# A change to a kernel

A Trainium2 kernel in raw Bass. Each change is traced through the code before it is run; then its result is given, and at the end why.

## The inputs

From the reference program:

~~~python
kernel_name = 'mk_gnn_preln_d1_gnn_r32_fc3a4d'
_drawn_inputs = setup_inputs
def setup_inputs(seed: int=0):
    np.random.seed(seed)
    _w = jnp.asarray
    def _rec_inputs():
        import jax
        import jax.numpy as jnp
        _gk = jax.random.key(seed)
        x = -0.0003713 + 1 * jax.random.normal(jax.random.fold_in(_gk, 1), (50000, 256), jnp.float32)
        src = jax.random.randint(jax.random.fold_in(_gk, 2), (25000,), 0, 50000, jnp.int32)
        dst = jax.random.randint(jax.random.fold_in(_gk, 3), (25000,), 0, 50000, jnp.int32)
        _o = jnp.argsort(dst, stable=True)
        src = src[_o]
        dst = dst[_o]
        edge_attr_64 = 0.000189758 + 1.00013 * jax.random.normal(jax.random.fold_in(_gk, 11), (25000, 64), jnp.float32)
        return (x, src, dst, edge_attr_64)
    x, src, dst, edge_attr_64 = _rec_inputs()
    def _L0_gnn_setup():
        import jax, jax.numpy as jnp
        import numpy as np
        N_NODES = 50000
        N_EDGES = 25000
        NODE_DIM = 256
        EDGE_DIM = 64
        HIDDEN = 512
        OUT_DIM = 256
        key = jax.random.key(seed)
        ks = jax.random.split(key, 6)
        node_features = jax.random.normal(ks[0], (N_NODES, NODE_DIM), dtype=jnp.float32)
        edge_index = jax.random.randint(ks[1], (2, N_EDGES), 0, N_NODES, dtype=jnp.int64)
        edge_features = jax.random.normal(ks[2], (N_EDGES, EDGE_DIM), dtype=jnp.float32)
        in_dim = EDGE_DIM + NODE_DIM
        W1 = jax.random.normal(ks[3], (in_dim, HIDDEN), dtype=jnp.float32) * (1.0 / np.sqrt(in_dim))
        b1 = jnp.zeros((HIDDEN,), dtype=jnp.float32)
        W2 = jax.random.normal(ks[4], (HIDDEN, OUT_DIM), dtype=jnp.float32) * (1.0 / np.sqrt(HIDDEN))
        b2 = jnp.zeros((OUT_DIM,), dtype=jnp.float32)
        return {'node_features': node_features, 'edge_index': edge_index, 'edge_features': edge_features, 'W1': W1, 'b1': b1, 'W2': W2, 'b2': b2}
    _L0_gnn_all = _L0_gnn_setup()
    _L0_gnn_in = {k: v for k, v in _L0_gnn_all.items() if k in ('W1', 'b1', 'W2', 'b2')}
    del _L0_gnn_all
    return {'x': x, 'src': src, 'dst': dst, 'edge_attr_64': edge_attr_64, 'L0_gnn_W1': _L0_gnn_in['W1'], 'L0_gnn_b1': _L0_gnn_in['b1'], 'L0_gnn_W2': _L0_gnn_in['W2'], 'L0_gnn_b2': _L0_gnn_in['b2']}
def setup_inputs(seed=0):
    import zlib
    import numpy as np
    out = dict(_drawn_inputs(seed))
    spreads = {'L0_gnn_b1': (0.0, 0.1), 'L0_gnn_b2': (0.0, 0.1)}
    factors = {}
    for name, (base, spread) in spreads.items():
        noise = np.random.default_rng([zlib.crc32(name.encode()), seed]).standard_normal(out[name].shape)
        drawn = base * np.exp(spread * noise) if base else spread * noise
        out[name] = jnp.asarray(drawn.astype(out[name].dtype))
    for name, factor in factors.items():
        out[name] = (out[name] * factor).astype(out[name].dtype)
    return out
~~~

## The kernel

This version passes the check below. Parts that the changes do not touch are left out, as marked.

~~~python
from contextlib import ExitStack
import concourse.bass as bass
from concourse import mybir
ALU = mybir.AluOpType
ACT = mybir.ActivationFunctionType
AX_X = mybir.AxisListType.X
F32 = mybir.dt.float32
F32R = mybir.dt.float32r
BF16 = mybir.dt.bfloat16
I32 = mybir.dt.int32
U32 = mybir.dt.uint32
P = 128
SUB = 4
TILE = SUB * P
EPS = 1e-5
def past(eng, sem, value):
    if not isinstance(value, int) or value > 0:
        eng.wait_ge(sem, value)
def build(nc, x, src, dst, edge_attr, w1, b1, w2, b2, out):
    N, D = x.shape
    E, DE = edge_attr.shape
    H = w1.shape[1]
    CD, CH = D // P, H // P
    assert w1.shape[0] == DE + D and w2.shape == (H, D) and 2 * DE == P and CD == 2 and CH == 4
    QP = 32
    QN = P // QP
    QF = D // QN
    MOVED = 16 * QN
    assert QF == CD * QP
    TILES = -(-N // TILE)
# ... lines 31 to 34 left out
    EP, GR = 125, 20
    ER_ = E // EP
    GP = ER_ // GR
    assert EP * GP * GR == E
    KS = SUB + 1
    CAP = E - P
    HALO = P
    EVEN = EP // 16 * 16
    WIDE = ER_ + 2 * HALO
# ... lines 44 to 47 left out
    with ExitStack() as ctx:
        def sb(name, shape, dt=F32):
            return ctx.enter_context(nc.sbuf_tensor(name, shape, dt))
        def ps(name, shape, dt=F32):
            return ctx.enter_context(nc.psum_tensor(name, shape, dt))
        def sem(name):
            return ctx.enter_context(nc.semaphore(name))
# ... lines 55 to 57 left out
        base = sb("base", [P, TILES, SUB])
        half = sb("half", [P, SUB])
        eps = sb("eps", [P, SUB])
        ones_bf = sb("ones_bf", [P, 1], BF16)
        ones_f = sb("ones_f", [P, 1])
# ... lines 63 to 92 stand in the diff
        X = [sb(f"X{b}", [P, SUB, D]) for b in range(2)]
        XB = [sb(f"XB{b}", [P, SUB, D]) for b in range(2)]
        O = [sb(f"O{b}", [P, SUB, D]) for b in range(2)]
        HN = [sb(f"HN{b}", [P, SUB, D]) for b in range(2)]
        HQ = [sb(f"HQ{b}", [P, SUB * QN, QF]) for b in range(2)]
        stats = [sb(f"stats{b}", [P, SUB, 6]) for b in range(2)]
        mv = [sb(f"mv{b}", [P, SUB, 2]) for b in range(2)]
        veps = [sb(f"veps{b}", [P, SUB]) for b in range(2)]
        negm = [sb(f"negm{b}", [P, SUB]) for b in range(2)]
        rstd = [sb(f"rstd{b}", [P, SUB]) for b in range(2)]
# ... lines 103 to 108 stand in the diff
        OH = [sb(f"OH{b}", [P, SUB, P], F32R) for b in range(2)]
        HT = sb("HT", [P, CD, TILE])
        HT_hi = [sb(f"HT_hi{b}", [P, CD, TILE], F32R) for b in range(2)]
        HT_lo = [sb(f"HT_lo{b}", [P, CD, TILE], F32R) for b in range(2)]
# ... lines 113 to 133 left out
        g_means_dram = nc.dram_tensor("g_means_dram", (N, DE), F32).ap()
        g_tab_dram = nc.dram_tensor("g_tab_dram", (N, 2), F32).ap()
        table_dram = nc.dram_tensor("table_dram", (E, 2), F32).ap()
        PA = ps("PA", [P, TILE])
        PS = ps("PS", [P, 2, 256])
        P1 = [ps(f"P1{i}", [P, TILE]) for i in range(4)]
        P2 = [ps(f"P2{i}", [P, 2 * D]) for i in range(2)]
        def bank(m):
            return P1[(m + 2) % CH]
        def out_bank(j):
            return (P2 + P1)[j]
        def nodes(t):
# ... lines 146 to 151 stand in the diff
        s_w = [sem(f"s_w{i}") for i in range(4)]
        s_b2 = sem("s_b2")
        s_dst = sem("s_dst")
        s_wide = sem("s_wide")
        s_dstw = sem("s_dstw")
# ... lines 157 to 175 stand in the diff
        s_rest = sem("s_rest")
        s_win = [sem(f"s_win{b}") for b in range(2)]
        s_xb = sem("s_xb")
        s_stats = sem("s_stats")
        s_mv = sem("s_mv")
        s_pool = sem("s_pool")
# ... lines 182 to 187 stand in the diff
        s_oh = sem("s_oh")
        s_sum = sem("s_sum")
        s_hq = [sem(f"s_hq{b}") for b in range(2)]
        s_th = sem("s_th")
        s_hhi = sem("s_hhi")
# ... lines 193 to 222 left out
        def into_quadrants(eng, b):
            for q in range(QN):
                eng.dma_start(HQ[b][q * QP:(q + 1) * QP, :, :],
                              HN[b][:, :, q * QF:(q + 1) * QF]).then_inc(s_hq[b], 16)
# ... lines 227 to 234 stand in the diff
                if isinstance(t, int) and t == TILES - 1:
                    sp.dma_start(X[b][0:PART, FULL, :], x[N - PART:N, :]).then_inc(s_rest, 16)
                    sp.wait_ge(s_rest, 16)
                    sp.dma_start(X[b][:, 0:FULL, :],
# ... lines 239 to 245 stand in the diff
                                                                     max_val=most)
                return values
            def load_windows(t, b):
                if isinstance(t, int):
                    past(sp, s_es, t - 1)
                    past(sp, s_rel, t - 1)
                where = start_i[0:1, t * KS:t * KS + SUB] if isinstance(t, int) else start_i[0:1, bass.ds(t * KS, SUB)]
                with sp.If(flag[0] == 0):
                    s = starts(where, CAP)
                    for k in range(SUB):
                        sp.dma_start(ER[b][:, k, :], edge_attr[bass.ds(s[k], P), :]).then_inc(s_win[b], 16)
                        sp.dma_start(DT[b][:, k, :], table_dram[bass.ds(s[k], P), :]).then_inc(s_win[b], 16)
                with sp.Else():
                    s = starts(where, N - P)
                    for k in range(SUB):
# ... lines 261 to 266 stand in the diff
                if isinstance(t, int) and t == TILES - 1:
                    sp.wait_ge(s_fin, SUB * t + FULL)
# ... lines 269 to 271 left out
                    sp.dma_start(out[N - PART:N, :], O[b][0:PART, FULL, :]).then_inc(s_out[b], 16)
                else:
# ... lines 274 to 302 stand in the diff
            sp.wait_ge(s_wide, 2)
            for first, n in ((0, EVEN), (EVEN, EP - 1 - EVEN)):
                after = bass.AP(dst.tensor, dst.offset + (first + 1) * ER_, [[ER_, n], [1, HALO]])
                sp.dma_start(dst_w[first:first + n, HALO + ER_:WIDE], after).then_inc(s_dstw, 16)
            for first, n in ((1, EVEN), (1 + EVEN, EP - 1 - EVEN)):
                ahead_of = bass.AP(dst.tensor, dst.offset + first * ER_ - HALO, [[ER_, n], [1, HALO]])
                sp.dma_start(dst_w[first:first + n, 0:HALO], ahead_of).then_inc(s_dstw, 16)
            sp.wait_ge(s_x[0], 16)
# ... lines 311 to 331 stand in the diff
            move(3, 1)
            store(1, 1)
            with sp.Fori(1, TILES // 2 - 2) as i:
                for h in range(2):
                    load_x(2 * i + (h + 3), (h + 3) % 2)
                    load_windows(2 * i + (h + 3), (h + 3) % 2)
# ... lines 338 to 346 left out
            sp.wait_ge(s_out[0], 16 * (TILES // 2))
            sp.wait_ge(s_out[1], 16 * (TILES // 2 + 1))
        @block.gpsimd
        def _(pool):
            def norm(t, b):
                pool.wait_ge(s_mv, SUB * t + SUB)
                past(pool, s_ln, SUB * (t - 1))
                pool.tensor_tensor(veps[b][:], mv[b][:, :, 1], eps[:], ALU.add).then_inc(s_pool, 1)
                pool.tensor_scalar(negm[b][:], mv[b][:, :, 0], -1.0, None, ALU.mult).then_inc(s_pool, 1)
                pool.wait_ge(s_pool, 3 * t + 2)
                pool.tensor_tensor(rstd[b][:], veps[b][:], half[:], ALU.pow).then_inc(s_pool, 1)
                pool.wait_ge(s_pool, 3 * t + 3)
# ... lines 359 to 366 stand in the diff
                pool.tensor_tensor(E_both[b][:, :, 1, :], ES[b][:], E_both[b][:, :, 0, :], ALU.subtract).then_inc(s_elo, 1)
# ... lines 368 to 374 stand in the diff
            pool.memset(ones_bf[:], 1.0).then_inc(s_const, 1)
            pool.memset(ones_f[:], 1.0).then_inc(s_const, 1)
# ... lines 377 to 409 stand in the diff
            with pool.If(flag != 0):
                zero = below[:, 0:GP // 2, :].rearrange("p a b -> p (a b)").bitcast(F32)
                width = zero.shape[1]
                pool.wait_ge(s_found, 1)
# ... lines 414 to 416 left out
                total = (N + EP) * (DE + 1)
                per = total // EP
                assert per * EP == total
                rows = flat.rearrange("(p r) -> p r", p=EP)
                pieces = [(a, min(a + width, per)) for a in range(0, per, width)]
                for a, z in pieces:
                    pool.dma_start(rows[:, a:z], zero[:, 0:z - a]).then_inc(s_gclear, 16)
# ... lines 424 to 431 left out
                with pool.Fori(0, SLOTS) as i:
# ... lines 433 to 436 left out
                    pool.indirect_dma_start(g_old[:], None, g_sums_dram[:, :],
                                            bass.IndirectOffsetOnAxis(ap=g_dst[:].bitcast(U32), axis=0)).then_inc(s_gold, 16)
# ... lines 439 to 444 left out
                with pool.Fori(0, BLOCKS) as i:
                    pool.dma_start(g_blk[:], g_sums_dram[bass.ds(i * (EP * NQ), EP * NQ), :]
                                   .rearrange("(p q) d -> p q d", p=EP)).then_inc(s_gn, 16)
                    pool.wait_ge(s_gnv, 3 * i + 3)
# ... lines 449 to 459 stand in the diff
            pool.tensor_tensor(w2_both[:, :, 1, :], w2_raw[:], w2_both[:, :, 0, :], ALU.subtract).then_inc(s_wlo, 1)
            norm(2, 0)
# ... lines 462 to 467 stand in the diff
            pool.wait_ge(s_oh, 3 * SUB)
            residual_in(2, 0)
# ... lines 470 to 481 left out
        def _(act):
            act.dma_start(X[0][:], x[0:TILE, :].rearrange("(j p) d -> p j d", p=P)).then_inc(s_x[0], 16)
            for q in range(QN):
                act.dma_start(w1_raw[q * QP:(q + 1) * QP, :, :],
                              w1[DE + q * QF:DE + (q + 1) * QF, :].rearrange("(c f) h -> f c h", f=QP)).then_inc(s_w[0], 16)
            act.dma_start(b2_row[:], b2.rearrange("(o d) -> o d", o=1).to_broadcast([P, D])).then_inc(s_b2, 16)
            def layernorm(t, b, js=range(SUB)):
# ... lines 489 to 495 stand in the diff
                    act.activation(into, rows, ACT.Relu, bias=shift[b][:, j:j + 1],
                                   scale=rstd[b][:, j:j + 1]).then_inc(s_ln, 1)
            def edges_high(t, b):
                act.wait_ge(s_es, t + 1)
                past(act, s_sum, t - 1)
                act.activation(E_both[b][:, :, 0, :], ES[b][:], ACT.Copy).then_inc(s_ehi, 1)
            def transposed_high(t, b):
                past(act, s_l1, CH * (t - 1))
                for c in range(CD):
                    act.wait_ge(s_th, 2 * t + c + 1)
                    act.activation(HT_hi[b][:, c, :], turned(t, c), ACT.Copy).then_inc(s_hhi, 1)
            def means_high(t):
                past(act, s_l1, CH * t)
                act.wait_ge(s_sum, t + 1)
                act.activation(QB[0:DE, :], PA[0:DE, :], ACT.Copy).then_inc(s_qhi, 1)
                act.wait_ge(s_qhi, 2 * t + 1)
                act.activation(QA[0:DE, :], QB[0:DE, :], ACT.Copy).then_inc(s_qhi, 1)
            def hidden_high(t):
                for m in range(CH):
                    act.wait_ge(s_l1, CH * t + m + 1)
# ... lines 516 to 538 stand in the diff
            means_high(1)
            edges_high(2, 0)
            hidden_high(1)
            transposed_high(2, 0)
            means_high(2)
# ... lines 544 to 555 left out
            hidden_high(TILES - 1)
        @block.vector
        def _(dve):
            def stat(t, b, js):
                if js[0] == 0:
# ... lines 561 to 571 stand in the diff
                if not isinstance(t, int):
                    ends(t, b)
                for j in range(SUB):
                    dve.bn_aggr(mv[b][:, j, :], stats[b][:, j, :]).then_inc(s_mv, 1)
            dve.memset(dst_w[0:1, 0:HALO], -1).then_inc(s_wide, 1)
            dve.memset(dst_w[96:EP, HALO + ER_:WIDE], 1 << 20).then_inc(s_wide, 1)
            dve.memset(QB[DE:P, :].bitcast(F32), 1.0).then_inc(s_ones, 1)
            dve.wait_ge(s_dst, 32)
            dve.tensor_copy(lasts[:], dst_w[:, HALO:HALO + ER_].rearrange("p (g r) -> p g r", r=GR)[:, :, GR - 1]).then_inc(s_srch, 1)
            dve.wait_ge(s_srch, 1)
            dve.wait_ge(s_const, 1)
# ... lines 583 to 610 stand in the diff
                    dve.wait_ge(s_hq[b], moved(t, b))
                dve.transpose(HT[:, c, :].rearrange("p (j n k) -> p k j n", j=SUB, k=QN),
                              HQ[b][:, :, c * QP:(c + 1) * QP].rearrange("p (k j) f -> p k j f", k=QN)).then_inc(s_th, 1)
            def transposed_low(t, b):
                for c in range(CD):
                    dve.wait_ge(s_hhi, 2 * t + c + 1)
                    if c == 0:
                        past(dve, s_l1, CH * (t - 1))
                    dve.tensor_tensor(HT_lo[b][:, c, :], turned(t, c), HT_hi[b][:, c, :], ALU.subtract).then_inc(s_hlo, 1)
            def means_low(t):
                dve.wait_ge(s_qhi, 2 * t + 1)
                dve.tensor_tensor(QA[DE:P, :], PA[0:DE, :], QB[0:DE, :], ALU.subtract).then_inc(s_qpart, 1)
                dve.wait_ge(s_qpart, t + 1)
                dve.tensor_tensor(QA[DE:P, 0:P], PA[DE:P, 0:P], QA[DE:P, 0:P], ALU.add).then_inc(s_qlo, 1)
# ... lines 625 to 629 left out
            def residual(t, b, j):
                dve.wait_ge(s_l2, SUB * t + j + 1)
                if j == 0:
                    dve.wait_ge(s_xb, t + 1)
                    past(dve, s_out[b], 16 * (t // 2) if isinstance(t, int) else 8 * t - 8 * b)
                some = slice(0, min(P, nodes(t).stop - j * P))
                dve.tensor_tensor(XB[b][some, j, :], out_bank(j)[some, D:2 * D], XB[b][some, j, :],
                                  ALU.add).then_inc(s_half, 1)
                dve.wait_ge(s_half, SUB * t + j + 1)
                dve.tensor_tensor(O[b][some, j, :], out_bank(j)[some, 0:D], XB[b][some, j, :], ALU.add).then_inc(s_fin, 1)
            def step(t, b, later=True, latest=True):
# ... lines 641 to 660 left out
                for j in groups(t)[1:]:
                    residual(t, b, j)
            dve.wait_ge(s_const, 6)
            dve.wait_ge(s_alike, 1)
            dve.tensor_tensor_scan(ahead[:, 0:HALO + ER_], alike[:, 0:HALO + ER_], alike[:, 0:HALO + ER_], 0.0,
                                   ALU.mult, ALU.add).then_inc(s_runs, 1)
# ... lines 667 to 683 stand in the diff
                    dve.wait_ge(s_gin, 32 * i + 32)
                    dve.tensor_copy(g_dstf[:], g_dst[:]).then_inc(s_gv, 1)
                    dve.wait_ge(s_gv, 9 * i + 1)
                    dve.tensor_scalar(g_row[:], iota_row[0:EP, 0:EP], 0.0, g_dstf[:], ALU.mult, ALU.add).then_inc(s_gv, 1)
                    dve.wait_ge(s_gp, 2 * i + 1)
                    dve.tensor_scalar(g_same[:], PA[0:EP, 0:EP], g_dstf[:], None, ALU.is_equal).then_inc(s_gv, 1)
                    dve.tensor_scalar(g_earlier[:], iota_row[0:EP, 0:EP], part_id[0:EP, :], None, ALU.is_lt).then_inc(s_gv, 1)
                    dve.wait_ge(s_gv, 9 * i + 4)
                    dve.tensor_tensor(g_earlier[:], g_earlier[:], g_same[:], ALU.mult).then_inc(s_gv, 1)
                    dve.wait_ge(s_gv, 9 * i + 5)
                    dve.tensor_reduce(g_count[:], g_earlier[:], AX_X, ALU.max).then_inc(s_gv, 1)
                    dve.scalar_tensor_tensor(out=g_move[:], in0=part_id[0:EP, :], scalar=float(N), in1=g_dstf[:],
                                             op0=ALU.add, op1=ALU.subtract).then_inc(s_gv, 1)
                    dve.wait_ge(s_gv, 9 * i + 7)
                    dve.scalar_tensor_tensor(out=g_idx[:], in0=g_move[:], scalar=g_count[:], in1=g_dstf[:],
                                             op0=ALU.mult, op1=ALU.add).then_inc(s_gv, 1)
                    dve.wait_ge(s_gold, 16 * i + 16)
                    dve.wait_ge(s_gp, 2 * i + 2)
                    dve.tensor_tensor(g_new[:], g_old[:], PS[0:EP, 0, 0:DE + 1], ALU.add).then_inc(s_gv, 1)
                with dve.Fori(0, BLOCKS) as i:
                    dve.wait_ge(s_gn, 16 * i + 16)
                    dve.tensor_scalar(g_cnt[:], g_blk[:, :, DE:DE + 1], 1.0, None, ALU.max).then_inc(s_gnv, 1)
                    dve.wait_ge(s_gnv, 3 * i + 1)
                    dve.reciprocal(g_rcp[:], g_cnt[:]).then_inc(s_gnv, 1)
# ... lines 708 to 713 stand in the diff
                for j in range(SUB):
# ... lines 715 to 727 stand in the diff
            onehot(1, 1)
            means_low(1)
            for j in range(SUB):
                residual(0, 0, j)
            ends(2, 0)
# ... lines 733 to 736 left out
            aggregate(3, 1)
            hidden_low(1, CH - 1)
            transpose(2, 0, 0)
            transpose(2, 0, 1)
            transposed_low(2, 0)
# ... lines 742 to 749 stand in the diff
                    step(2 * i + h, h)
            step(TILES - 2, 0, latest=False)
            step(TILES - 1, 1, later=False, latest=False)
        @block.tensor
        def _(pe):
            found = PS[:].rearrange("p a b -> p (a b)")
            pe.wait_ge(s_const, 3)
            for g in range(GP):
                pe.wait_ge(s_below, g + 1)
# ... lines 759 to 766 stand in the diff
                past(pe, s_qhi, 2 * t)
                past(pe, s_qlo, t)
                pe.matmul(PA[:, 0:P], E_both[b][:, 0, :, :].rearrange("p a d -> p (a d)"), OH[b][:, 0, :],
                          start=True, stop=True)
                for k in groups(t)[1:]:
                    cols = slice(k * P, (k + 1) * P)
                    pe.matmul(PA[0:DE, cols], E_both[b][:, k, 0, :], OH[b][:, k, :], start=(k == 1), stop=False)
                    last = pe.matmul(PA[0:DE, cols], E_both[b][:, k, 1, :], OH[b][:, k, :], start=False,
                                     stop=(k == groups(t)[-1]))
                last.then_inc(s_sum, 1)
            def layer1_nodes(t, b, m):
# ... lines 778 to 781 left out
                cols = slice(m * P, (m + 1) * P)
# ... lines 783 to 786 left out
            def layer1_means(t, m):
# ... lines 788 to 790 left out
                cols = slice(m * P, (m + 1) * P)
                pe.matmul(bank(m)[:, nodes(t)], wa_hi[:, cols], QA[:, nodes(t)], start=False, stop=False)
                pe.matmul(bank(m)[:, nodes(t)], wb_lo[:, cols], QB[:, nodes(t)], start=False, stop=True).then_inc(s_l1, 1)
            def layer2(t):
                for j, ms in ((0, (0, 1, 2)), (1, (0, 1, 2)), (0, (3,)), (1, (3,)), (2, (0, 1, 2, 3)), (3, (0, 1, 2, 3))):
                    if j not in groups(t):
                        continue
                    rows = slice(j * P, min((j + 1) * P, nodes(t).stop))
# ... lines 799 to 810 left out
            def step(t, b, later=True):
                for m in range(CH):
# ... lines 813 to 815 left out
                    if m == 1 and later and not (isinstance(t, int) and t < 2):
                        edge_means(t + 1, 1 - b)
                if isinstance(t, int) and t == 0:
# ... lines 819 to 826 stand in the diff
                    pe.wait_ge(s_ln, SUB * t + j + 1)
                    for c in range(CD):
                        last = pe.transpose(P2[c][:, j * P:(j + 1) * P], HN[t][:, j, c * P:(c + 1) * P], ident[:])
# ... lines 830 to 858 stand in the diff
                for h in range(2):
                    step(2 * i + h, h)
            step(TILES - 2, 0)
            step(TILES - 1, 1, later=False)
# ... lines 863 to 879 left out
~~~

## The check

Each version is built for the chip and then run in the instruction-level simulator with its race detector on. The run must end, and the outputs must be finite and agree with the reference within bounds. A version can fail by a data race, a semaphore race, a deadlock, NaN or inf, wrong values, a read of memory that it has not written, or a refusal by the build. The simulator fills memory that was never written with NaN and refuses most reads of bytes that still belong to an earlier tile. The race detector takes semaphore waits and drains, with what follows from them, as order. Queue order serves between TensorE's matmuls and transposes, except in the row-tile case below; on another engine it does not order a compute instruction's write after an earlier compute instruction's read, whatever the distance. It also counts as data races, when nothing orders them, two engines on one PSUM bank and 32-partition quadrant, reads included; two matmuls from different row tiles of one tiling mode into one bank and quadrant; and two Pool instructions in which different Q7 cores both read or both write the same 16 partitions, the cores being counted from each operand's start partition. A wait on an engine's compute instruction covers its earlier compute instructions. Most reads of SBUF or PSUM bytes last written under another tensor's name are refused, padding included.

## Change 1, to the kernel above

~~~diff
--- before.py
+++ after.py
@@ -63,30 +63,28 @@
         b2_row = sb("b2_row", [P, D])
         w1_raw = sb("w1_raw", [P, CD, H])
         wa_raw = sb("wa_raw", [P, H])
-        b1_raw = sb("b1_raw", [P, H])
+        ab_raw = sb("ab_raw", [P, H])
         w2_raw = sb("w2_raw", [P, CH, D])
         w1_hi = sb("w1_hi", [P, CD, H], F32R)
         w1_lo = sb("w1_lo", [P, CD, H], F32R)
         wa_hi = sb("wa_hi", [P, H], F32R)
         wb_lo = sb("wb_lo", [P, H], F32R)
-        b1_hi = sb("b1_hi", [P, H], F32R)
+        ab_hi = sb("ab_hi", [P, H], F32R)
         w2_both = sb("w2_both", [P, CH, 2, D], F32R)
         dst_w = sb("dst_w", [EP, WIDE], I32)
+        dst_f = sb("dst_f", [EP, WIDE])
         alike = sb("alike", [EP, WIDE])
         ahead = sb("ahead", [EP, WIDE])
         behind = sb("behind", [EP, WIDE])
-        total = sb("total", [EP, ER_])
         table = sb("table", [EP, ER_, 2])
         lasts = sb("lasts", [EP, GP])
         thresholds = sb("thresholds", [EP, TILES, KS])
         below = sb("below", [EP, GP, KS * TILES], BF16)
-        dst_f = sb("dst_f", [EP, WIDE])
         rise = sb("rise", [EP, WIDE - 1])
         least = sb("least", [EP, 1])
         fall = sb("fall", [EP, 1])
-        start_f = sb("start_f", [1, KS * TILES])
         start_i = sb("start_i", [1, KS * TILES], I32)
-        end_f = sb("end_f", [1, TILES, SUB])
+        rank_f = sb("rank_f", [1, KS * TILES])
         reach = sb("reach", [1, TILES, SUB])
         longest = sb("longest", [1, 1])
         flag_i = sb("flag_i", [1, 1], I32)
@@ -103,6 +101,7 @@
         shift = [sb(f"shift{b}", [P, SUB]) for b in range(2)]
         ER = [sb(f"ER{b}", [P, SUB, DE]) for b in range(2)]
         DT = [sb(f"DT{b}", [P, SUB, 2]) for b in range(2)]
+        share = [sb(f"share{b}", [P, SUB]) for b in range(2)]
         rel = [sb(f"rel{b}", [P, SUB]) for b in range(2)]
         ES = [sb(f"ES{b}", [P, SUB, DE]) for b in range(2)]
         E_both = [sb(f"E_both{b}", [P, SUB, 2, DE], F32R) for b in range(2)]
@@ -146,6 +145,10 @@
             return slice(0, LAST if isinstance(t, int) and t == TILES - 1 else TILE)
         def groups(t):
             return range(GROUPS if isinstance(t, int) and t == TILES - 1 else SUB)
+        def rows_of(t, b):
+            if isinstance(t, int) and t == 2:
+                return HQ[1][:].rearrange("p (j q) f -> p j (q f)", j=SUB)
+            return X[b][:]
         def turned(t, c):
             return P2[c][:] if isinstance(t, int) and t < 2 else HT[:, c, :]
         s_const = sem("s_const")
@@ -157,19 +160,21 @@
         s_alike = sem("s_alike")
         s_rise = sem("s_rise")
         s_ones = sem("s_ones")
+        s_turned = sem("s_turned")
         s_target = sem("s_target")
         s_runs = sem("s_runs")
         s_table = sem("s_table")
         s_tabled = sem("s_tabled")
+        s_again = sem("s_again")
         s_whi = sem("s_whi")
         s_wlo = sem("s_wlo")
         s_wblo = sem("s_wblo")
         s_below = sem("s_below")
         s_fall = sem("s_fall")
         s_fallen = sem("s_fallen")
+        s_ranks = sem("s_ranks")
         s_found = sem("s_found")
         s_srch = sem("s_srch")
-        s_first = sem("s_first")
         s_starti = sem("s_starti")
         s_start = sem("s_start")
         s_x = [sem(f"s_x{b}") for b in range(2)]
@@ -182,6 +187,7 @@
         s_norm = sem("s_norm")
         s_ln = sem("s_ln")
         s_rel = sem("s_rel")
+        s_share = sem("s_share")
         s_ehi = sem("s_ehi")
         s_es = sem("s_es")
         s_elo = sem("s_elo")
@@ -227,8 +233,9 @@
         @block.sync
         def _(sp):
             def load_x(t, b):
-                past(sp, s_ln, SUB * (t - 1))
-                past(sp, s_xb, t - 1)
+                if not (isinstance(t, int) and t == 2):
+                    past(sp, s_ln, SUB * (t - 1))
+                    past(sp, s_xb, t - 1)
                 if not isinstance(t, int):
                     past(sp, s_es, t - 1)
                     past(sp, s_rel, t - 1)
@@ -239,7 +246,7 @@
                                  x[t * TILE:N - PART, :].rearrange("(j p) d -> p j d", p=P)).then_inc(s_x[b], 16)
                 else:
                     rows = x[t * TILE:(t + 1) * TILE, :] if isinstance(t, int) else x[bass.ds(t * TILE, TILE), :]
-                    sp.dma_start(X[b][:], rows.rearrange("(j p) d -> p j d", p=P)).then_inc(s_x[b], 16)
+                    sp.dma_start(rows_of(t, b), rows.rearrange("(j p) d -> p j d", p=P)).then_inc(s_x[b], 16)
             flag = []
             def starts(where, most):
                 _, values = nc.values_load_multi_w_load_instructions(where, engines=[mybir.EngineType.SP], min_val=0,
@@ -261,6 +268,8 @@
                         sp.dma_start(ER[b][:, k, :], g_means_dram[bass.ds(s[k], P), :]).then_inc(s_win[b], 16)
                         sp.dma_start(DT[b][:, k, :], g_tab_dram[bass.ds(s[k], P), :]).then_inc(s_win[b], 16)
             def move(t, b):
+                if isinstance(t, int) and t == 3:
+                    sp.wait_ge(s_xb, 3)
                 sp.wait_ge(s_ln, SUB * t + SUB)
                 into_quadrants(sp, b)
             def store(t, b):
@@ -274,29 +283,30 @@
                     sp.wait_ge(s_fin, SUB * t + SUB)
                     rows = out[t * TILE:(t + 1) * TILE, :] if isinstance(t, int) else out[bass.ds(t * TILE, TILE), :]
                     sp.dma_start(rows.rearrange("(j p) d -> p j d", p=P), O[b][:]).then_inc(s_out[b], 16)
-            def search_windows(b):
-                with sp.If(flag[0] == 0):
-                    s = starts(start_i[0:1, 0:SUB], CAP)
-                    for k in range(SUB):
-                        sp.dma_start(ER[b][:, k, :], edge_attr[bass.ds(s[k], P), :]).then_inc(s_win[b], 16)
-                    sp.wait_ge(s_target, 2)
-                    sp.wait_ge(s_table, 1)
-                    into = table_dram.rearrange("(p r) o -> p r o", p=EP)
-                    for rows in (slice(0, EVEN), slice(EVEN, EP)):
-                        sp.dma_start(into[rows, :, :], table[rows, :, :]).then_inc(s_tabled, 16)
-                    load_x(2, 0)
-                    sp.wait_ge(s_tabled, 32)
-                    for k in range(SUB):
-                        sp.dma_start(DT[b][:, k, :], table_dram[bass.ds(s[k], P), :]).then_inc(s_win[b], 16)
-                with sp.Else():
-                    load_x(2, 0)
+            def first_windows(b):
+                s = starts(start_i[0:1, 0:SUB], CAP)
+                for k in (0, 1):
+                    sp.dma_start(ER[b][:, k, :], edge_attr[bass.ds(s[k], P), :]).then_inc(s_win[b], 16)
+                sp.wait_ge(s_target, 1)
+                sp.wait_ge(s_table, 1)
+                into = table_dram.rearrange("(p r) o -> p r o", p=EP)
+                for rows in (slice(0, EVEN), slice(EVEN, EP)):
+                    sp.dma_start(into[rows, :, :], table[rows, :, :]).then_inc(s_tabled, 16)
+                for k in (2, 3):
+                    sp.dma_start(ER[b][:, k, :], edge_attr[bass.ds(s[k], P), :]).then_inc(s_win[b], 16)
+                sp.wait_ge(s_tabled, 32)
+                for k in range(SUB):
+                    sp.dma_start(DT[b][:, k, :], table_dram[bass.ds(s[k], P), :]).then_inc(s_win[b], 16)
+            def first_again(b):
+                with sp.If(flag[0] != 0):
+                    sp.wait_ge(s_win[b], 128)
                     sp.wait_ge(s_gout, 16 * BLOCKS)
                     sp.wait_ge(s_gid, 16)
                     sp.wait_ge(s_gst, 1)
                     s = starts(start_i[0:1, 0:SUB], N - P)
                     for k in range(SUB):
-                        sp.dma_start(ER[b][:, k, :], g_means_dram[bass.ds(s[k], P), :]).then_inc(s_win[b], 16)
-                        sp.dma_start(DT[b][:, k, :], g_tab_dram[bass.ds(s[k], P), :]).then_inc(s_win[b], 16)
+                        sp.dma_start(ER[b][:, k, :], g_means_dram[bass.ds(s[k], P), :]).then_inc(s_again, 16)
+                        sp.dma_start(DT[b][:, k, :], g_tab_dram[bass.ds(s[k], P), :]).then_inc(s_again, 16)
             for rows in (slice(0, EVEN), slice(EVEN, EP)):
                 sp.dma_start(dst_w[rows, HALO:HALO + ER_],
                              dst.rearrange("(p r) -> p r", p=EP)[rows, :]).then_inc(s_dst, 16)
@@ -311,21 +321,24 @@
             for a in range(2):
                 sp.dma_start(wa_raw[a * DE:(a + 1) * DE, :], w1[0:DE, :]).then_inc(s_w[1], 16)
             sp.wait_ge(s_const, 7)
+            sp.dma_start(ab_raw[0:DE, :], w1[0:DE, :]).then_inc(s_w[2], 16)
             for p in (64, 96):
-                sp.dma_start(b1_raw[p:p + 1, :], b1.rearrange("(o h) -> o h", o=1)).then_inc(s_w[2], 16)
+                sp.dma_start(ab_raw[p:p + 1, :], b1.rearrange("(o h) -> o h", o=1)).then_inc(s_w[2], 16)
             load_x(1, 1)
             for a in range(2):
                 sp.dma_start(w2_raw[:, 2 * a:2 * a + 2, :],
                              w2[2 * a * P:2 * (a + 1) * P, :].rearrange("(c p) d -> p c d", p=P)).then_inc(s_w[3], 16)
+            load_x(2, 0)
             sp.wait_ge(s_starti, 1)
+            first_windows(0)
             sp.wait_ge(s_start, 1)
             flag.append(sp.value_load(flag_i[0:1, 0:1], min_val=0, max_val=1 << 20))
-            search_windows(0)
+            first_again(0)
             load_windows(1, 1)
             load_windows(2, 0)
+            load_windows(3, 1)
+            load_x(3, 1)
             move(2, 0)
-            load_x(3, 1)
-            load_windows(3, 1)
             store(0, 0)
             load_windows(4, 0)
             load_x(4, 0)
@@ -359,8 +372,9 @@
                 pool.tensor_tensor(shift[b][:], negm[b][:], rstd[b][:], ALU.mult).then_inc(s_norm, 1)
             def edges_scaled(t, b):
                 pool.wait_ge(s_win[b], 128 * (t // 2 + 1) if isinstance(t, int) else 64 * t + (128 - 64 * b))
+                pool.wait_ge(s_share, t + 1)
                 past(pool, s_elo, t - 1)
-                pool.tensor_tensor(ES[b][:], ER[b][:], DT[b][:, :, 1:2].to_broadcast([P, SUB, DE]),
+                pool.tensor_tensor(ES[b][:], ER[b][:], share[b][:].unsqueeze(2).to_broadcast([P, SUB, DE]),
                                    ALU.mult).then_inc(s_es, 1)
             def edges_low(t, b):
                 pool.wait_ge(s_ehi, t + 1)
@@ -368,7 +382,7 @@
             def residual_in(t, b):
                 past(pool, s_fin, SUB * (t - 1))
                 pool.wait_ge(s_x[b], 16 * (t // 2 + 1) if isinstance(t, int) else 8 * t + (16 - 8 * b))
-                pool.tensor_tensor(XB[b][:], X[b][:], b2_row[:].unsqueeze(1).to_broadcast([P, SUB, D]),
+                pool.tensor_tensor(XB[b][:], rows_of(t, b), b2_row[:].unsqueeze(1).to_broadcast([P, SUB, D]),
                                    ALU.add).then_inc(s_xb, 1)
             pool.iota(thresholds[:], pattern=[[TILE, TILES], [P, KS]], base=0, channel_multiplier=0,
                       allow_small_or_imprecise_dtypes=True).then_inc(s_const, 1)
@@ -377,33 +391,28 @@
             pool.memset(half[:], -0.5).then_inc(s_const, 1)
             pool.memset(eps[:], EPS).then_inc(s_const, 1)
             pool.memset(alike[:, 0:1], 0.0).then_inc(s_const, 1)
-            pool.memset(b1_raw[:], 0.0).then_inc(s_const, 1)
+            pool.memset(ab_raw[:], 0.0).then_inc(s_const, 1)
             pool.memset(ident[:], 0.0).then_inc(s_const, 1)
             pool.wait_ge(s_const, 8)
             pool.affine_select(out=ident[:], in_=ident[:], compare_op=ALU.not_equal, fill=1.0, base=0,
                                pattern=[[-1, P]], channel_multiplier=1).then_inc(s_const, 1)
-            pool.wait_ge(s_dst, 32)
-            pool.wait_ge(s_dstw, 64)
-            pool.tensor_copy(dst_f[:], dst_w[:]).then_inc(s_target, 1)
-            pool.wait_ge(s_target, 1)
-            pool.tensor_tensor(rise[:], dst_f[:, 1:WIDE], dst_f[:, 0:WIDE - 1], ALU.subtract).then_inc(s_rise, 1)
-            pool.tensor_copy(table[:, :, 0], dst_f[:, HALO:HALO + ER_]).then_inc(s_target, 1)
-            pool.wait_ge(s_b2, 16)
-            pool.wait_ge(s_x[0], 16)
-            pool.wait_ge(s_target, 2)
-            residual_in(0, 0)
-            pool.wait_ge(s_xb, 1)
-            pool.wait_ge(s_first, 1)
-            pool.tensor_copy(start_i[:], start_f[:]).then_inc(s_starti, 1)
             pool.iota(iota_row[:], pattern=[[1, P]], base=0, channel_multiplier=0,
                       allow_small_or_imprecise_dtypes=True).then_inc(s_const, 1)
             pool.iota(part_id[:], pattern=[[0, 1]], base=0, channel_multiplier=1,
                       allow_small_or_imprecise_dtypes=True).then_inc(s_const, 1)
             pool.iota(base[:], pattern=[[TILE, TILES], [P, SUB]], base=0, channel_multiplier=0,
                       allow_small_or_imprecise_dtypes=True).then_inc(s_const, 1)
+            pool.memset(ab_hi[:].bitcast(F32), 0.0).then_inc(s_const, 1)
+            pool.wait_ge(s_turned, 3)
+            pool.tensor_tensor(rise[:], dst_f[:, 1:WIDE], dst_f[:, 0:WIDE - 1], ALU.subtract).then_inc(s_rise, 1)
+            pool.tensor_copy(table[:, :, 0], dst_f[:, HALO:HALO + ER_]).then_inc(s_target, 1)
             norm(0, 0)
+            pool.wait_ge(s_table, 1)
             pool.wait_ge(s_whi, 1)
             pool.tensor_tensor(w1_lo[:], w1_raw[:], w1_hi[:], ALU.subtract).then_inc(s_wlo, 1)
+            pool.wait_ge(s_whi, 4)
+            pool.wait_ge(s_const, 13)
+            pool.tensor_tensor(wb_lo[:], ab_raw[:], ab_hi[:], ALU.subtract).then_inc(s_wblo, 1)
             norm(1, 1)
             pool.wait_ge(s_start, 1)
             flag = pool.value_load(flag_i[0:1, 0:1], min_val=0, max_val=1 << 20)
@@ -449,11 +458,7 @@
                     pool.dma_start(g_means_dram[bass.ds(i * (EP * NQ), EP * NQ), :]
                                    .rearrange("(p q) d -> p q d", p=EP), g_mean[:]).then_inc(s_gout, 16)
                     pool.wait_ge(s_gout, 16 * i + 16)
-            pool.wait_ge(s_whi, 3)
-            pool.tensor_tensor(wb_lo[0:DE, :], wa_raw[0:DE, :], wa_hi[0:DE, :], ALU.subtract).then_inc(s_wblo, 1)
-            pool.wait_ge(s_wblo, 1)
-            pool.tensor_tensor(wb_lo[96:P, :], b1_raw[96:P, :], b1_hi[96:P, :], ALU.subtract).then_inc(s_wblo, 1)
-            pool.wait_ge(s_wblo, 2)
+                pool.wait_ge(s_again, 128)
             edges_scaled(0, 0)
             edges_low(0, 0)
             pool.wait_ge(s_whi, 5)
@@ -462,6 +467,8 @@
             edges_scaled(1, 1)
             edges_low(1, 1)
             pool.wait_ge(s_oh, 2 * SUB)
+            pool.wait_ge(s_b2, 16)
+            residual_in(0, 0)
             residual_in(1, 1)
             edges_scaled(2, 0)
             edges_low(2, 0)
@@ -489,7 +496,7 @@
                 past(act, s_hq[b], moved(t - 2, b))
                 act.wait_ge(s_norm, t + 1)
                 for j in js:
-                    rows, into = X[b][:, j, :], HN[b][:, j, :]
+                    rows, into = rows_of(t, b)[:, j, :], HN[b][:, j, :]
                     if isinstance(t, int) and t < 2:
                         rows = rows.rearrange("p (q c f) -> p q c f", q=QN, c=CD)
                         into = into.rearrange("p (c q f) -> p q c f", q=QN, c=CD)
@@ -516,23 +523,32 @@
                     if m == 0:
                         past(act, s_l2, SUB * t)
                     act.activation(H1_hi[:, m, nodes(t)], bank(m)[:, nodes(t)], ACT.Relu).then_inc(s_1hi, 1)
+            act.wait_ge(s_dst, 32)
+            act.activation(dst_f[:, HALO:HALO + ER_], dst_w[:, HALO:HALO + ER_], ACT.Copy).then_inc(s_turned, 1)
+            act.wait_ge(s_dstw, 64)
+            for cols in (slice(0, HALO), slice(HALO + ER_, WIDE)):
+                act.activation(dst_f[:, cols], dst_w[:, cols], ACT.Copy).then_inc(s_turned, 1)
             act.wait_ge(s_rise, 1)
             act.activation(alike[:, 1:WIDE], rise[:], ACT.Relu, bias=ones_f[0:EP, :], scale=-1.0).then_inc(s_alike, 1)
+            found = PS[:].rearrange("p a b -> p (a b)")
+            act.wait_ge(s_found, 1)
+            act.activation(rank_f[:], found[0:1, 0:KS * TILES], ACT.Copy).then_inc(s_ranks, 1)
             act.wait_ge(s_w[0], 16 * QN)
             act.activation(w1_hi[:], w1_raw[:], ACT.Copy).then_inc(s_whi, 1)
             act.wait_ge(s_w[1], 32)
             act.activation(wa_hi[:], wa_raw[:], ACT.Copy).then_inc(s_whi, 1)
-            act.wait_ge(s_w[2], 32)
-            act.activation(b1_hi[DE:P, :], b1_raw[DE:P, :], ACT.Copy).then_inc(s_whi, 1)
-            act.activation(wb_lo[64:96, :], b1_raw[64:96, :], ACT.Copy).then_inc(s_whi, 1)
+            act.wait_ge(s_w[2], 48)
+            act.wait_ge(s_const, 13)
+            act.activation(ab_hi[96:P, :], ab_raw[96:P, :], ACT.Copy).then_inc(s_whi, 1)
+            act.activation(ab_hi[0:DE, :], ab_raw[0:DE, :], ACT.Copy).then_inc(s_whi, 1)
             layernorm(0, 0)
             transposed_high(0, 0)
-            layernorm(1, 1)
             act.wait_ge(s_w[3], 32)
             act.activation(w2_both[:, :, 0, :], w2_raw[:], ACT.Copy).then_inc(s_whi, 1)
+            layernorm(1, 1)
             edges_high(0, 0)
+            means_high(0)
             transposed_high(1, 1)
-            means_high(0)
             hidden_high(0)
             edges_high(1, 1)
             layernorm(2, 0)
@@ -561,11 +577,13 @@
                     dve.wait_ge(s_x[b], 16 * (t // 2 + 1) if isinstance(t, int) else 8 * t + (16 - 8 * b))
                     past(dve, s_mv, SUB * (t - 1))
                 for j in js:
-                    dve.bn_stats(stats[b][:, j, :], X[b][:, j, :]).then_inc(s_stats, 1)
+                    dve.bn_stats(stats[b][:, j, :], rows_of(t, b)[:, j, :]).then_inc(s_stats, 1)
             def ends(t, b):
                 dve.wait_ge(s_win[b], 128 * (t // 2 + 1) if isinstance(t, int) else 64 * t + (128 - 64 * b))
                 first = base[:, t, :] if isinstance(t, int) else base[:, bass.ds(t, 1), :].rearrange("p o j -> p (o j)")
                 dve.tensor_tensor(rel[b][:], DT[b][:, :, 0], first, ALU.subtract).then_inc(s_rel, 1)
+                past(dve, s_es, t - 1)
+                dve.reciprocal(share[b][:], DT[b][:, :, 1]).then_inc(s_share, 1)
             def aggregate(t, b):
                 past(dve, s_norm, t - 1)
                 dve.wait_ge(s_stats, SUB * t + SUB)
@@ -583,28 +601,12 @@
             for g in range(GP):
                 dve.tensor_scalar(below[:, g, :], thresholds[:].rearrange("p t k -> p (t k)"), lasts[:, g:g + 1],
                                   None, ALU.is_gt).then_inc(s_below, 1)
-            dve.wait_ge(s_rise, 1)
-            dve.tensor_reduce(least[:], rise[:, HALO:HALO + ER_], AX_X, ALU.min).then_inc(s_srch, 1)
-            dve.wait_ge(s_srch, 2)
-            dve.tensor_scalar(fall[:], least[:], 0.0, None, ALU.is_lt).then_inc(s_fall, 1)
+            stat(0, 0, range(SUB))
+            aggregate(0, 0)
             found = PS[:].rearrange("p a b -> p (a b)")
             dve.wait_ge(s_found, 1)
-            dve.tensor_scalar(start_f[:], found[0:1, 0:KS * TILES], float(GR), float(CAP), ALU.mult,
-                              ALU.min).then_inc(s_first, 1)
-            dve.tensor_scalar(end_f[:], found[0:1, 0:KS * TILES].rearrange("p (t k) -> p t k", k=KS)[:, :, 1:KS],
-                              float(GR), float(E - GR), ALU.mult, ALU.min).then_inc(s_srch, 1)
-            dve.wait_ge(s_first, 1)
-            dve.wait_ge(s_srch, 3)
-            dve.tensor_tensor(reach[:], end_f[:], start_f[:].rearrange("p (t k) -> p t k", k=KS)[:, :, 0:SUB],
-                              ALU.subtract).then_inc(s_srch, 1)
-            dve.wait_ge(s_srch, 4)
-            dve.tensor_reduce(longest[:], reach[:].rearrange("p t k -> p (t k)"), AX_X, ALU.max).then_inc(s_srch, 1)
-            dve.wait_ge(s_srch, 5)
-            dve.wait_ge(s_fallen, 1)
-            dve.scalar_tensor_tensor(out=flag_i[:], in0=longest[:], scalar=float(P - GR), in1=PA[0:1, 0:1],
-                                     op0=ALU.is_gt, op1=ALU.add).then_inc(s_start, 1)
-            stat(0, 0, range(SUB))
-            aggregate(0, 0)
+            dve.tensor_scalar(start_i[:], found[0:1, 0:KS * TILES], float(GR), float(CAP), ALU.mult,
+                              ALU.min).then_inc(s_starti, 1)
             def transpose(t, b, c):
                 if c == 0:
                     past(dve, s_hlo, 2 * t)
@@ -667,17 +669,31 @@
             dve.tensor_tensor_scan(behind[:, WIDE - 2:HALO - 1:-1], alike[:, WIDE - 1:HALO:-1],
                                    alike[:, WIDE - 1:HALO:-1], 0.0, ALU.mult, ALU.add).then_inc(s_runs, 1)
             dve.wait_ge(s_runs, 2)
-            dve.scalar_tensor_tensor(out=total[:], in0=ahead[:, HALO:HALO + ER_], scalar=1.0,
-                                     in1=behind[:, HALO:HALO + ER_], op0=ALU.add, op1=ALU.add).then_inc(s_runs, 1)
-            dve.wait_ge(s_runs, 3)
-            dve.reciprocal(table[:, :, 1], total[:]).then_inc(s_table, 1)
+            dve.scalar_tensor_tensor(out=table[:, :, 1], in0=ahead[:, HALO:HALO + ER_], scalar=1.0,
+                                     in1=behind[:, HALO:HALO + ER_], op0=ALU.add, op1=ALU.add).then_inc(s_table, 1)
+            dve.tensor_reduce(least[:], rise[:, HALO:HALO + ER_], AX_X, ALU.min).then_inc(s_srch, 1)
+            dve.wait_ge(s_srch, 2)
+            dve.tensor_scalar(fall[:], least[:], 0.0, None, ALU.is_lt).then_inc(s_fall, 1)
+            ranks = found[0:1, 0:KS * TILES].rearrange("p (t k) -> p t k", k=KS)
+            dve.wait_ge(s_ranks, 1)
+            dve.scalar_tensor_tensor(out=reach[:], in0=ranks[:, :, 1:KS], scalar=1.0,
+                                     in1=rank_f[:].rearrange("p (t k) -> p t k", k=KS)[:, :, 0:SUB],
+                                     op0=ALU.mult, op1=ALU.subtract).then_inc(s_srch, 1)
+            dve.wait_ge(s_srch, 3)
+            dve.tensor_reduce(longest[:], reach[:].rearrange("p t k -> p (t k)"), AX_X, ALU.max).then_inc(s_srch, 1)
             stat(1, 1, range(SUB))
             aggregate(1, 1)
+            transposed_low(0, 0)
+            dve.wait_ge(s_srch, 4)
+            dve.wait_ge(s_fallen, 1)
+            dve.scalar_tensor_tensor(out=flag_i[:], in0=longest[:], scalar=float((P - GR) // GR), in1=PA[0:1, 0:1],
+                                     op0=ALU.is_gt, op1=ALU.add).then_inc(s_start, 1)
             dve.wait_ge(s_start, 1)
             flag = dve.value_load(flag_i[0:1, 0:1], min_val=0, max_val=1 << 20)
             with dve.If(flag != 0):
                 dve.wait_ge(s_const, 12)
                 dve.wait_ge(s_starti, 1)
+                dve.wait_ge(s_win[0], 128)
                 dve.tensor_scalar(start_i[:], thresholds[0:1].rearrange("p t k -> p (t k)"), float(N - P), None,
                                   ALU.min).then_inc(s_gst, 1)
                 with dve.Fori(0, SLOTS) as i:
@@ -708,6 +724,7 @@
                     dve.wait_ge(s_gnv, 3 * i + 2)
                     dve.tensor_tensor(g_mean[:], g_blk[:, :, 0:DE], g_rcp[:].to_broadcast([EP, NQ, DE]),
                                       ALU.mult).then_inc(s_gnv, 1)
+                dve.wait_ge(s_again, 128)
             def onehot(t, b):
                 dve.wait_ge(s_rel, t + 1)
                 past(dve, s_sum, t - 1)
@@ -715,13 +732,12 @@
                     dve.tensor_scalar(OH[b][:, j, :], iota_row[:], rel[b][:, j:j + 1], None,
                                       ALU.is_equal).then_inc(s_oh, 1)
             dve.wait_ge(s_const, 12)
-            transposed_low(0, 0)
+            ends(0, 0)
+            onehot(0, 0)
             stat(2, 0, range(SUB))
             aggregate(2, 0)
-            ends(0, 0)
-            onehot(0, 0)
+            means_low(0)
             transposed_low(1, 1)
-            means_low(0)
             for m in range(CH):
                 hidden_low(0, m)
             ends(1, 1)
@@ -742,8 +758,7 @@
             means_low(2)
             ends(3, 1)
             onehot(3, 1)
-            residual(1, 1, 0)
-            for j in range(1, SUB):
+            for j in range(SUB):
                 residual(1, 1, j)
             with dve.Fori(1, TILES // 2 - 1) as i:
                 for h in range(2):
@@ -759,8 +774,6 @@
                 last = pe.matmul(found[0:1, 0:KS * TILES], ones_bf[0:EP, :], below[:, g, :], start=(g == 0),
                                  stop=(g == GP - 1))
             last.then_inc(s_found, 1)
-            pe.wait_ge(s_fall, 1)
-            pe.matmul(PA[0:1, 0:1], ones_f[0:EP, :], fall[:], start=True, stop=True).then_inc(s_fallen, 1)
             def edge_means(t, b):
                 pe.wait_ge(s_oh, SUB * t + SUB)
                 pe.wait_ge(s_elo, t + 1)
@@ -819,8 +832,6 @@
                     pe.wait_ge(s_whi, 5)
                     pe.wait_ge(s_wlo, 2)
                 layer2(t)
-            pe.wait_ge(s_start, 1)
-            flag = pe.value_load(flag_i[0:1, 0:1], min_val=0, max_val=1 << 20)
             pe.wait_ge(s_const, 9)
             def turn(t):
                 for j in range(SUB):
@@ -830,29 +841,33 @@
                         if j == SUB - 1:
                             last.then_inc(s_th, 1)
             turn(0)
+            pe.wait_ge(s_fall, 1)
+            pe.matmul(PA[0:1, 0:1], ones_f[0:EP, :], fall[:], start=True, stop=True).then_inc(s_fallen, 1)
+            pe.wait_ge(s_whi, 1)
+            for c in range(CD):
+                pe.wait_ge(s_hhi, c + 1)
+                for m in range(CH):
+                    pe.matmul(bank(m)[:], w1_hi[:, c, m * P:(m + 1) * P], HT_hi[0][:, c, :], start=(c == 0), stop=False)
+            pe.wait_ge(s_wlo, 1)
+            for c in range(CD):
+                for m in range(CH):
+                    pe.matmul(bank(m)[:], w1_lo[:, c, m * P:(m + 1) * P], HT_hi[0][:, c, :], start=False, stop=False)
+            pe.wait_ge(s_start, 1)
+            flag = pe.value_load(flag_i[0:1, 0:1], min_val=0, max_val=1 << 20)
             with pe.If(flag != 0):
                 with pe.Fori(0, SLOTS) as i:
                     pe.wait_ge(s_gv, 9 * i + 2)
                     pe.transpose(PA[0:EP, 0:EP], g_row[:], ident[0:EP, 0:EP]).then_inc(s_gp, 1)
                     pe.wait_ge(s_gv, 9 * i + 3)
                     pe.matmul(PS[0:EP, 0, 0:DE + 1], g_same[:], g_edges[:], start=True, stop=True).then_inc(s_gp, 1)
-            pe.wait_ge(s_whi, 1)
-            for c in range(CD):
-                pe.wait_ge(s_hhi, c + 1)
-                for m in range(CH):
-                    pe.matmul(bank(m)[:], w1_hi[:, c, m * P:(m + 1) * P], HT_hi[0][:, c, :], start=(c == 0), stop=False)
+            edge_means(0, 0)
             pe.wait_ge(s_hlo, 2)
             turn(1)
-            pe.wait_ge(s_wlo, 1)
-            for c in range(CD):
-                for m in range(CH):
-                    pe.matmul(bank(m)[:], w1_lo[:, c, m * P:(m + 1) * P], HT_hi[0][:, c, :], start=False, stop=False)
-            edge_means(0, 0)
             for c in range(CD):
                 for m in range(CH):
                     pe.matmul(bank(m)[:], w1_hi[:, c, m * P:(m + 1) * P], HT_lo[0][:, c, :], start=False, stop=False)
             pe.wait_ge(s_ones, 1)
-            pe.wait_ge(s_wblo, 2)
+            pe.wait_ge(s_wblo, 1)
             step(0, 0)
             step(1, 1)
             with pe.Fori(1, TILES // 2 - 1) as i:
~~~

### Trace

1. Hunks in order.
 - Buffers: `ab_raw`/`ab_hi` replace `b1_raw`/`b1_hi`; `rank_f` replaces `start_f`/`end_f`; `total` goes; `share` is new. `rows_of(2, b)` is a view of `HQ[1]`.
 - Semaphores: `s_turned`, `s_again`, `s_ranks`, `s_share` come; `s_first` goes.
 - SP: `load_x(2,0)` goes to `HQ[1]`, earlier and without waits; `move(3,1)` waits `s_xb` 3; `first_windows`/`first_again` replace `search_windows`; `s_w[2]` now gets three DMAs.
 - Pool: `edges_scaled` multiplies by `share`; `dst_f` leaves Pool; `wb_lo` becomes one subtraction; `residual_in(0,0)` is later.
 - ACT: fills `dst_f`, copies PSUM `PS` to `rank_f`, fills `ab_hi`; the order of the first tiles changes.
 - DVE: `start_i` comes straight from `PS`; counts go raw into `table`; `reach` uses ranks; the flag is later.
 - PE: the `fall` matmul into `PA`, the flag read and `edge_means(0,0)` move.

2. Constants count. `s_const`: thresholds 1, ones_bf 2, ones_f 3, half 4, eps 5, alike 6, `ab_raw` 7, ident 8, affine_select 9, iota_row 10, part_id 11, base 12, `ab_hi` 13. SP waits 7 before the DMAs into `ab_raw`; ACT waits 13 before writing `ab_hi`. Both match.

3. Is the bias still complete? `ab_raw` rows 0 to 63 hold w1, rows 64 and 96 hold b1, the others 0. `ab_hi` gets rows 0 to 63 and 96 to 127; rows 64 to 95 stay 0. `wb_lo = ab_raw - ab_hi` gives row 64 = b1 rounded to F32R and row 96 = b1 minus its high part. Rows 0 to 63 hold the low part of w1. `QB[DE:P]` is 1.0, so the sum is b1. `s_w[2]` 48 = three DMAs. `s_whi`: w1_hi 1, wa_hi 2, `ab_hi` 3 and 4, w2 5; Pool waits 4, PE waits 5. Closed.

4. Is `dst_f` complete when `rise` reads it? ACT writes 128:328 after `s_dst` 32, then 0:128 and 328:456 after `s_dstw` 64. `pool.wait_ge(s_turned, 3)` covers all three. The DVE memsets of the halos precede the halo DMAs by `sp.wait_ge(s_wide, 2)`. Destinations stay below 2^24 and the Trainium skill gives ScalarE fp32 internals, so they are exact. ACT reads `ones_f` after `s_rise` 1, a later Pool instruction than its memset. Closed.

5. `PS` is one bank: 2 * 256 * 4 = 2048 bytes. `TILES` = 98 and `KS` = 5, so `found[0:1, 0:490]` is 1960 bytes in partition 0. PE fills it and increments `s_found`. Who reads it now?
 - ACT: `act.wait_ge(s_found, 1)` then `act.activation(rank_f[:], found[0:1, 0:KS * TILES], ACT.Copy).then_inc(s_ranks, 1)`.
 - DVE: `dve.wait_ge(s_found, 1)` then `dve.tensor_scalar(start_i[:], found[0:1, 0:KS * TILES], ...).then_inc(s_starti, 1)`.
 - DVE later: `reach` reads `ranks` after `dve.wait_ge(s_ranks, 1)`.
 The third is ordered after the ACT read. Are the first two ordered with each other?

6. From ACT to DVE: before `start_i`, DVE waits `s_dst` 32, `s_srch` 1, `s_const` 1, then in `stat(0,0)` `s_x[0]` 16, in `aggregate(0,0)` `s_stats` 4, and `s_found` 1. The `s_x[0]` increment comes from a DMA that ACT issues at its start, before its `PS` read, so it orders nothing after that read. `s_found` comes from PE after `s_const` 3 and `s_below`, which DVE increments. No wait there needs `s_ranks` or a later ACT instruction. `dve.wait_ge(s_ranks, 1)` stands after the `start_i` read and does not guard it.

7. From DVE to ACT: before the rank copy ACT waits `s_dst`, `s_dstw` 64, `s_rise` 1, `s_found` 1. `s_rise` comes from Pool after `s_const` 8 and `s_turned` 3. `s_dstw` follows `s_wide` 2, two memsets early on DVE. `s_found` follows the `below` instructions on DVE, all earlier than `start_i`. Nothing waits on `s_starti`. So the ACT read and the DVE read of bank `PS`, quadrant 0, are unordered. The Trainium skill's PSUM page says that ScalarE read against VectorE read on one bank and quadrant raises `PSUM_COLLISION`; the check counts reads too. This is a data race. The before version had only DVE reading `PS` here.

8. Other places. `HQ[1]` for tile 2: its readers are `stat(2)`, `layernorm(2)` and `residual_in(2)`. `move(3,1)` waits `s_xb` 3 and `s_ln` 16, and `s_ln` past 12 implies `norm(2)` and so the stats of tile 2. Tiles 0 and 1 transpose through `P2`, not `HQ`. Closed.

9. `share[b]`: `past(dve, s_es, t - 1)` precedes its rewrite, and Pool waits `s_share` t + 1 before reading. `table[:, :, 1]` holds 1 + ahead + behind, whose reciprocal is the old value. SP waits `s_target` 1 and `s_table` 1 before storing `table`. Closed.

10. `PA` and `P2`: DVE reads `PA[0:1, 0:1]` after `s_fallen`, and PE writes `PA` again only after `s_start`. `transposed_low(0,0)` waits `s_hhi` for each c, so DVE is on `P2[0]` while ACT may be on `P2[1]`, which are different banks. `turn(1)` waits `s_hlo` 2. Closed.

11. Is there a cycle? The flag needs `s_fallen`, which needs `turn(0)`, `s_ln` 4 and `norm(0,0)`; none needs the flag. `means_high(0)` needs `s_sum` 1, hence `s_oh` 4 and `s_elo` 1. `edges_high(0,0)` stands before it on ACT, and `ends(0,0)`/`onehot(0,0)` on DVE do not wait for it. `turn(1)` follows `edge_means(0,0)` and `transposed_high(1,1)` follows `means_high(0)`. `residual_in(0,0)` needs only `s_oh` 8. No cycle.

12. Flag: old limit 108 over `GR` = 20, new limit `(P - GR) // GR` = 5 ranks. A rank difference of 6 is 120 > 108 and one of 5 is 100, so the limits agree away from the clamp. Evenly drawn edges average 64 per 128 nodes, so which path runs matters little to the finding, since both `PS` reads come before the flag.

13. Ranking: the only fault found is the unordered ACT and DVE read pair on `PS`, which lacks an order on every run and comes early. The forecast is a data race on a PSUM bank.

Verdict before the run: it fails with a data race (chance of passing: 7 in 100).

### Result

The version failed with a data race.

~~~text
PsumBankConflict: PSUM bank conflict (core 0): DVE READ(PS) and the earlier Activation READ(PS) both use PSUM bank 1, partitions 0-31, and nothing orders them: the earlier instruction is Activation instruction #11 and engine DVE is only synchronized with Activation instructions through #0.
Prior Instruction I-1831 : ACT Activation wait:S[s_found]>=1 out=[dt.float32@rank_f_set:[[490, 1], [1, 490]]] in=[dt.float32@PS_set:[[512, 1], [1, 490]], 0, 1, 0] func=ActivationFunctionType.Copy  update:S[s_ranks]++1
Current Instruction I-2087 : DVE TensorScalarPtr wait:S[s_found]>=1 out=[dt.int32@start_i_set:[[490, 1], [1, 490]]] in=[dt.float32@PS_set:[[512, 1], [1, 490]], 20, 24872] op0=AluOpType.mult reverse0=False op1=AluOpType.min reverse1=False apply_transpose=False is_tensor_scalar_addr=False is_scalar_tensor_tensor=False is_tensor_tensor_scan=False negate_second_output=False  update:S[s_starti]++1
~~~

## Trying a fix

Steps 5 to 7 found this fault: ACT I-1831 fills `rank_f` and DVE I-2087 fills `start_i`, both reading `PS` behind `s_found` alone, in bank 1, partitions 0-31. DVE must take its existing `s_ranks` order before `start_i` as well.

~~~diff
--- before.py
+++ after.py
@@ -606,4 +606,5 @@
             found = PS[:].rearrange("p a b -> p (a b)")
             dve.wait_ge(s_found, 1)
+            dve.wait_ge(s_ranks, 1)
             dve.tensor_scalar(start_i[:], found[0:1, 0:KS * TILES], float(GR), float(CAP), ALU.mult,
                               ALU.min).then_inc(s_starti, 1)
~~~

`s_ranks` is raised by the ACT copy itself, so its read of `PS` ends before DVE reads the bank for `start_i`, and the later `reach` read follows too. No count changes. The copy needs only `s_dst`, `s_dstw`, `s_rise` and `s_found`, whose DVE producers stand earlier, so no cycle forms. The remaining risk is a second fault in the reordered first tiles that this early stop hid. Chance of passing: 80 in 100.

The patched version passed the check.

The run confirms that the added wait removes the conflict and that the reordered first tiles pass; it was not run on a chip. The patch cures the fault: the DVE read now follows the ACT copy. It gives up their overlap, and `start_i`, with the `first_windows` loads that need it, now waits for the rank copy. The later `dve.wait_ge(s_ranks, 1)` is redundant. Holding the ACT copy behind `s_starti` would also serve.

## Why change 1 failed

A wait on the producer's semaphore orders each reader after the producer, not one reader after the other. Before the change only DVE read `PS` at this point, so one engine's reads needed no such order.

The rule comes from the message and from the Trainium skill's PSUM page: two engines on one bank and quadrant collide, reads included. That page measured wrong read data and error 1004 on trn2 for overlapping ScalarE and VectorE reads, so a chip would be harmed whenever the two coincide. That timing is not run.

The trace in hindsight. The forecast was right. Steps 5 to 7 decided it.

Step 7 is false in "Nothing waits on `s_starti`": SP has `sp.wait_ge(s_starti, 1)`, and DVE waits on it in its flag branch. ACT has no such wait, so the finding stands.

Step 11 is false in "`residual_in(0,0)` needs only `s_oh` 8": Pool also has `pool.wait_ge(s_b2, 16)`, and the call waits `s_x[0]` 16. These are input DMAs, so no cycle follows.

The pass of the patched version agrees with steps 2 to 4 and 8 to 10, and with the finding of no cycle in step 11, as far as the check reaches. The flag-set branch is likely not exercised, so the equal limits of step 12 rest on its arithmetic. The trace named no second fault, and none showed.

To carry over. When a change gives a second engine a read of a PSUM bank in a quadrant that another engine reads, check that one read is ordered after the other's completion, directly or through a chain of waits: a shared wait on the producer orders neither, and read against read on one bank and quadrant counts as a conflict.
